# A change to a kernel

A Trainium2 kernel in raw Bass. Each change is traced through the code before it is run; then its result is given, and at the end why.

## The inputs

From the reference program:

~~~python
kernel_name = 'mk_decoder_preln_d1_seqx_r4_80fc40'
~~~

The reference program's inputs, by name, type and shape:

~~~text
x: float32 [8, 256, 512]
ctx_512: float32 [8, 256, 128]
L0_attn_Wq: float32 [512, 512]
L0_attn_Wkv: float32 [512, 256]
L0_attn_Wo: float32 [512, 512]
L0_attn_bo: float32 [512]
L0_ffn_gate_w: float32 [32, 512]
L0_ffn_gate_bias: float32 [32]
L0_ffn_w1: float32 [32, 512, 256]
L0_ffn_w2: float32 [32, 256, 512]
L0_ffn_w3: float32 [32, 512, 256]
L0_ffn_shared_gate: float32 [512, 512]
L0_ffn_shared_up: float32 [512, 512]
L0_ffn_shared_down: float32 [512, 512]
~~~

## The kernel

This version passes the check below. Parts that the changes do not touch are left out, as marked.

~~~python
import numpy as np
import concourse.bass as bass
from concourse import mybir
from contextlib import ExitStack
F32 = mybir.dt.float32
F32R = mybir.dt.float32r
BF16 = mybir.dt.bfloat16
U32 = mybir.dt.uint32
ALU = mybir.AluOpType
ACT = mybir.ActivationFunctionType
AX = mybir.AxisListType
P = 128
B, S, D = 8, 256, 512
N = B * S
NT = N // P
DC = D // P
H, KVH, HD = 16, 4, 32
REP = H // KVH
GLOB = 64
SQ = S - GLOB
XH, XKV, XD = 32, 8, 16
XREP = XH // XKV
NE, TOPK, F, CAP = 32, 4, 256, 128
# ... lines 24 to 27 left out
SPLIT_ROWS = 3 * HD
ALIBI_ROWS = 4
SHIFT_ROWS = 2
XSPLIT_ROWS = 6 * XD
EU = 5
FETCH = 8
RING = 6
XRING = 3
# ... lines 36 to 50 left out
def constants():
# ... lines 52 to 56 left out
    slope = ((2.0 ** -0.5) ** np.arange(1, H + 1)).astype(np.float32)
# ... lines 58 to 61 left out
    wide = np.ones((1, SQ), np.float32)
    q_rows = np.stack([-s_hi[:, None] * wide, -(slope - s_hi)[:, None] * wide, l_hi, lift - l_hi])
    k_rows = np.ones((SHIFT_ROWS + ALIBI_ROWS, 2, KVH, P), np.float32)
# ... lines 65 to 74 left out
    return {"c_masks": masks, "c_mats": mats, "c_qrows": q_rows.astype(np.float32), "c_krows": k_rows,
            "c_small": small, "c_token": token, "c_slots": slots}
def build(nc, x, ctx, wq, wkv, wo, bo, gw, gb, w1, w2, w3, sg, su, sd,
          c_masks, c_mats, c_qrows, c_krows, c_small, c_token, c_slots, out):
# ... lines 79 to 87 left out
    with st:
        xnd = dram("xnd", [N, D])
        slot_table = dram("slot_table", [NE * CAP, 2], U32)
        res = sb("res", [P, RING * 2 * D])
        gw_s = sb("gw_s", [P, DC, NE])
        ident = sb("ident", [P, P])
# ... lines 94 to 103 left out
        bo_s = sb("bo_s", [P, D])
        qs = sb("qs", [P, H, SQ], F32R)
        ks = sb("ks", [P, 2, KVH, P], F32R)
        ARENA = 35328
        arena = sb("arena", [P, ARENA + XRING * DC * S])
        xt3 = arena[:, ARENA:].rearrange("p (b c n) -> p b c n", b=XRING, c=DC)
        top = [0]
        def place(cols, dt=F32):
            a = arena[:, top[0]:top[0] + cols]
            top[0] += cols
            assert top[0] <= ARENA, top[0]
# ... lines 115 to 117 left out
        wq_s = place(DC * D).rearrange("p (c n) -> p c n", c=DC)
        wkv_s = place(DC * 2 * P).rearrange("p (c n) -> p c n", c=DC)
        wo_s = place(DC * D).rearrange("p (c n) -> p c n", c=DC)
        xn1, xn2 = place(2 * D), place(2 * D)
        xt_at = top[0]
        xt = place(DC * S).rearrange("p (c n) -> p c n", c=DC)
# ... lines 124 to 129 left out
        at = place(DC * S).rearrange("p (c n) -> p c n", c=DC)
        xn3 = place(2 * D)
        ox_at = top[0]
        qf = place(DC * SQ).rearrange("p (c n) -> p c n", c=DC)
        qh = place(DC * SQ, dt=F32R).rearrange("p (c n) -> p c n", c=DC)
        ql = place(DC * SQ, dt=F32R).rearrange("p (c n) -> p c n", c=DC)
        ox = arena[:, ox_at:ox_at + XKV * S]
        xr_at = top[0]
        xr = place(DC * S)
        xp = [place(DC * S // 2, dt=BF16) for _ in range(3)]
        kr = place(S)
        kp = [place(S // 2, dt=BF16) for _ in range(3)]
        qxs = place(XH * S // 2, dt=BF16).rearrange("p (h n) -> p h n", h=XH)
        kxs = [place(XKV * S // 2, dt=BF16).rearrange("p (h n) -> p h n", h=XKV) for _ in range(2)]
        vx = place(2 * XKV * 2 * XD).rearrange("p (t h c) -> p t h c", t=2, h=XKV)
        ex_at = top[0]
        ex = [place(512) for _ in range(4)]
# ... lines 147 to 152 stand in the diff
        ht_sh = place(DC * S).rearrange("p (c n) -> p c n", c=DC)
        th_sh = place(S)
        gate_sh, up_sh = place(S), place(S)
        down_sh = arena[:, top[0] - 2 * S:top[0]]
        assert top[0] == ARENA, top[0]
        nxh, nxl = sb("nxh", [XH, S], BF16), sb("nxl", [XH, S], BF16)
        nmx = sb("nmx", [H, SQ])
        nmh, nml = sb("nmh", [H, SQ], F32R), sb("nml", [H, SQ], F32R)
        stats = {n: (sb(f"bnst{n}", [P, 2, 6]), sb(f"mv{n}", [P, 2, 2]), sb(f"rstd{n}", [P, 2])) for n in (1, 2, 3)}
        shift = {n: sb(f"shift{n}", [P, 2]) for n in (1, 3)}
        power = sb("power", [P, 2])
        asum = sb("asum", [P, 2])
        mx = sb("mx", [P, 2 * H])
        mxx = sb("mxx", [P, 2 * XH])
        rd = sb("rd", [P, SQ])
# ... lines 168 to 182 left out
        seen = sb("seen", [P, NE])
# ... lines 184 to 188 left out
        top[0] = 0
        h13, h2 = [], []
        for r in range(EU):
            h13.append(place(2 * DC * F).rearrange("p (a c f) -> p a c f", a=2, c=DC))
            h2.append(place(2 * D).rearrange("p (c n) -> p c n", c=2))
        xgt = [place(D).rearrange("p (c n) -> p c n", c=DC) for r in range(2)]
        th_e = [place(F) for r in range(2)]
        he = [place(F) for r in range(2)]
        hte = [place(2 * P).rearrange("p (c n) -> p c n", c=2) for r in range(2)]
        ye = [place(D) for r in range(2)]
        fetched = [place(D) for r in range(FETCH)]
        assert top[0] <= attention_top
        iw = sb("iw", [P, NE * 2], U32)
        pt, qa, qx, va, vb = ps("pt", 1024), ps("qa", 1024), ps("qx", 1024), ps("va", 512), ps("vb", 512)
        abank = [qa[:, 0:512], qa[:, 512:1024]]
        xbank = [qx[:, 0:512], qx[:, 512:1024]]
        quad = abank + xbank
# ... lines 206 to 212 stand in the diff
            wo_done c_t c_hi c_rem c_mid c_split vx_ready kxs_in n_t n_hi n_rem n_mid n_split
            qxs1_in qxs2_in xs_unit x_max xm_t x_rows xshift_in xst_unit xe_ready xpv_done ox_ready xo_t x2
            xnd_out t3_t xt3_ready g_mm gl_ready g_t th_ready chosen dve iw_in
            pos_t slot_ready sdat_ready init_out sc_out
            sh_gu sh_th sh_free sh_sig sh_ga sh_h sh_down sh_added
            xe_t xe_tr up_done th_done ga_done h_done ht_t ht_ready down_done y_ready""".split()
        s = {n: sem(n) for n in names}
        final_out = [sem(f"final_out{b}") for b in range(B)]
        late_in = {b: sem(f"x{b}_in") for b in range(RING, B)}
        wg_in = [sem(f"wg_in{r}") for r in range(EU)]
# ... lines 223 to 225 left out
        def tile(b, t, n=1):
            at_ = b % RING * (2 * D) + t * D
            return res[:, at_:at_ + n * D]
# ... lines 229 to 256 left out
        def hold(engine, semaphore, count):
            if isinstance(count, int):
# ... lines 259 to 263 left out
            engine.wait_ge(s["const_ready"], 1)
# ... lines 265 to 275 left out
        def query_half(engine, half, m, part):
            engine.dma_start(qxs[m:XSPLIT_ROWS:6, half * XHH:half * XHH + XHH],
                             xp[part][:, half * 2 * S:half * 2 * S + 2 * S]).then_inc(s[f"qxs{half + 1}_in"], 16)
# ... lines 279 to 282 left out
        def _(sp):
            def go(dst, src, signal):
                sp.dma_start(dst, src).then_inc(s[signal], 16)
            rows = x.rearrange("b (u p) d -> p (b u) d", p=P)
            out_rows = out.rearrange("b (u p) d -> p (b u) d", p=P)
            def tokens(b):
                return tile(b, 0, 2).rearrange("p (t d) -> p t d", t=2)
            def expert_in(e):
                r = e % EU
                for a, w in enumerate((w1, w3)):
# ... lines 293 to 315 stand in the diff
                    hold(sp, s["c_t"], k)
                    hold(sp, s["vx_ready"], k)
                    go(ctx_s.rearrange("p (t n) -> p t n", t=2),
                       ctx[bass.ds(k, 1)].rearrange("o (t p) n -> p (o t) n", p=P), "ctx_in")
                    hold(sp, s["k_split"], k + 1)
                    for m, part in enumerate((kh, kl, kh)):
                        for blk, j0 in enumerate((P, GLOB)):
                            go(ks[m:SPLIT_ROWS:3, blk].bitcast(F32), part.bitcast(F32)[:, j0:j0 + P], "ks_in")
# ... lines 324 to 329 stand in the diff
                       xn3.rearrange("p (t d) -> p t d", t=2), "xnd_out")
                if a:
                    sp.wait_ge(s["c_split"], k + 1)
                    if k >= 2:
                        sp.wait_ge(s["xst_unit"], k * XU - XU)
                    for m, part in enumerate((0, 1, 0, 1, 2, 0)):
                        go(kxs[k % 2][m:XSPLIT_ROWS:6], kp[part], "kxs_in")
                if k + 1 in late_in:
                    sp.wait_ge(final_out[k + 1 - RING], 16)
                    sp.dma_start(tokens(k + 1), rows[:, 2 * k + 2:2 * k + 4]).then_inc(late_in[k + 1], 16)
                if k == B:
                    sp.wait_ge(s["n_t"], B)
                    sp.wait_ge(s["vx_ready"], B)
                    for e in range(3):
                        expert_in(e)
                if x:
                    hold(sp, s["x_rows"], k)
                    go(qxs[96:97], nxh[:], "xshift_in")
                    go(qxs[97:98], nxl[:], "xshift_in")
                if a:
                    hold(sp, s["m_rows"], k + 1)
                    go(qs[100:101].bitcast(F32), nmh[:].bitcast(F32), "shift_in")
                    go(qs[101:102].bitcast(F32), nml[:].bitcast(F32), "shift_in")
                    if x:
                        sp.wait_ge(s["xst_unit"], k * XU - XU // 2)
                    for m, part, signal in Q_ROWS:
                        sp.wait_ge(s[signal], k + 1)
                        query_half(sp, 0, m, part)
                    if x:
                        sp.wait_ge(s["xst_unit"], k * XU)
                    for m, part, _ in Q_ROWS[:3]:
                        query_half(sp, 1, m, part)
            sp.wait_ge(s["t3_t"], B * 2)
            sp.wait_ge(s["xnd_out"], B * 16)
            for e in range(3, EU):
                expert_in(e)
            for b in range(POOLED // 6, B):
                sp.wait_ge(s["sh_added"], b * 2 + 2)
                sp.dma_start(out_rows[:, b * 2:b * 2 + 2], tokens(b)).then_inc(final_out[b], 16)
            for e in range(EU, NE):
                sp.wait_ge(s["down_done"], e - EU + 1)
                expert_in(e)
        @block.gpsimd
        def _(pool):
            def norm_scale(n, count):
                pool.wait_ge(s[f"ln{n}_stats"], count)
                nc.gpsimd.tensor_tensor(stats[n][2][:], stats[n][1][:, :, 1], power[:], ALU.pow
                                        ).then_inc(s[f"ln{n}_rstd"], 1)
            def norm_shift(n, count):
# ... lines 379 to 398 stand in the diff
                if up:
                    n = hiddens_before(i)
                    nc.gpsimd.tensor_scalar(th_sh, th_sh, 1.0, None, ALU.add).then_inc(s["sh_sig"], 1)
                    pool.wait_ge(s["sh_sig"], n + 1)
                    nc.gpsimd.tensor_tensor(th_sh, th_sh, gate_sh, ALU.mult).then_inc(s["sh_ga"], 1)
                    pool.wait_ge(s["sh_ga"], n + 1)
                    if m == 0:
                        pool.wait_ge(s["sh_down"], b * 2)
                    nc.gpsimd.tensor_tensor(ht_sh[:, m, :], th_sh, up_sh, ALU.mult).then_inc(s["sh_h"], 1)
                else:
                    nc.gpsimd.tensor_tensor(tile(b, m), tile(b, m), down_sh, ALU.add).then_inc(s["sh_added"], 1)
                    if m == 1:
                        pool.wait_ge(s["sh_added"], b * 2 + 2)
                        pool.dma_start(out.rearrange("b (u p) d -> p (b u) d", p=P)[:, b * 2:b * 2 + 2],
                                       tile(b, 0, 2).rearrange("p (t d) -> p t d", t=2)
                                       ).then_inc(final_out[b], 16)
# ... lines 415 to 420 stand in the diff
                    op.then_inc(s["bo_added"], 1)
                for v in range(XU):
                    for i in pieces_ending(k, v):
                        shared_out(i)
                if n:
                    norm_scale(1, k + 2)
                    norm_shift(1, k + 2)
                if a:
                    norm_scale(2, k + 1)
                if x:
                    norm_scale(3, k)
                    norm_shift(3, k)
                if g:
                    pool.wait_ge(s["slot_ready"], k - 1)
                    if isinstance(k, int) and k == 2:
                        pool.wait_ge(s["init_out"], 16)
                    nc.gpsimd.tensor_copy(sdat[:, :, 0].rearrange("p (t k) -> p t k", t=2),
                                          token[:, bass.ds(k * 2 - 4, 2)].unsqueeze(2).broadcast_to([P, 2, TOPK])
                                          ).then_inc(s["sdat_ready"], 1)
                    hold(pool, s["sdat_ready"], k - 1)
                    for c in range(2 * TOPK):
                        nc.gpsimd.indirect_dma_start(
                            slot_table, bass.IndirectOffsetOnAxis(ap=slot_u[:, c:c + 1], axis=0), sdat[:, c, :], None,
# ... lines 444 to 449 left out
            pool.dma_start(iw[:].rearrange("p (e c) -> p e c", c=2), slot_table.rearrange("(e p) c -> p e c", p=CAP)
# ... lines 451 to 475 left out
        def _(act):
            def copy(dst, src, signal, func=ACT.Copy, **kw):
                nc.scalar.activation(dst, src, func, **kw).then_inc(s[signal], 1)
            def norm_apply(n, b, dst):
                act.wait_ge(s[f"ln{n}_shift"], b + 1)
                for t in range(2):
                    op = nc.scalar.activation(dst[:, t * D:t * D + D], tile(b, t), ACT.Identity,
                                              bias=shift[n][:, t:t + 1], scale=stats[n][2][:, t:t + 1])
                op.then_inc(s[f"xn{n}"], 1)
            def token_sums(b, part=None):
                for p in range(3) if part is None else [part]:
                    if p == 0:
                        act.wait_ge(s["xn1"], b + 1)
                    if p < 2:
                        copy(junk, xn1[:, p * D:p * D + D], "abs_sum", ACT.Abs, accum_out=asum[:, p:p + 1])
# ... lines 491 to 510 stand in the diff
                if up:
                    n = hiddens_before(i)
                    act.wait_ge(s["sh_gu"], n + 1)
                    act.wait_ge(s["sh_h"], n)
                    act.wait_ge(s["sh_added"], downs_before(i))
                    nc.scalar.activation(th_sh, bank[:, 0:S], ACT.Tanh, scale=0.5)
                    nc.scalar.activation(gate_sh, bank[:, 0:S], ACT.Copy, scale=0.5)
                    copy(up_sh, bank[:, S:2 * S], "sh_free")
                else:
                    act.wait_ge(s["sh_down"], downs_before(i) + 1)
                    act.wait_ge(s["sh_h"], hiddens_before(i))
                    act.wait_ge(s["sh_added"], downs_before(i))
                    copy(down_sh, bank, "sh_free")
            def shared_tanh(i):
                if piece(i)[1]:
# ... lines 526 to 528 left out
                    copy(th_sh, bank_of(i)[:, 0:S], "sh_th", ACT.Tanh, scale=0.5)
            @pipelined(act)
            def _(k, a, x, g, n):
                if a:
                    act.wait_ge(s["cw_t"], k + 1)
                    copy(cwb, qa[:, 0:S], "cwb_ready", scale=float(HD) ** -0.5)
                    act.wait_ge(s["k_t"], k + 1)
                    act.wait_ge(s["ks_in"], k * 96)
                    nc.scalar.activation(kh, va[:, 0:S], ACT.Copy)
                    copy(vt, va[:, S:2 * S], "vt_ready")
                    act.wait_ge(s["q_scaled"], k + 1)
                    copy(qh, qf, "q_hi")
                if g:
# ... lines 542 to 545 left out
                    norm_apply(3, k - 2, xn3)
                def third_out(t):
# ... lines 548 to 550 left out
                    copy(xt3[:, (k - 2) % XRING, :, t * P:t * P + P],
                         pt[:, 0:512].rearrange("p (c n) -> p c n", c=DC), "xt3_ready")
                for v in range(XU):
                    if a and v == AT_CONTEXT - 3:
                        act.wait_ge(s["v_t"], k + 1)
                        copy(vs, va[:, 0:3 * P].rearrange("p (s n) -> p s n", s=3), "v_ready")
                    if a and v == AT_CONTEXT + 1:
                        act.wait_ge(s["c_t"], k + 1)
                        copy(kp[0], va[:, 0:S], "c_hi")
                    if a and v == AT_CONTEXT + 3:
                        act.wait_ge(s["c_rem"], k + 1)
                        copy(kp[1], kr, "c_mid")
# ... lines 563 to 566 left out
                    if g and v == AT_LOGITS + DC:
# ... lines 568 to 570 left out
                        copy(gl[:], vb[0:NE, 0:S], "gl_ready")
                    if g and v == AT_LOGITS + DC + 2:
# ... lines 573 to 575 left out
                        copy(sc[:], vb[:, S:S + 2 * NE].rearrange("p (t e) -> p t e", t=2), "th_ready", ACT.Tanh,
# ... lines 577 to 583 left out
                def cross(v):
# ... lines 585 to 587 left out
                    copy(ex[v % 4], xbank[v % 2], "xe_ready", ACT.Exp, scale=float(XD) ** -0.5)
                    if v % 8 == 1 and v > 8:
                        pair_out(v // 8 - 1)
                def pair_out(pair):
                    act.wait_ge(s["xpv_done"], k * XW - XW + pair * 4 + 4)
                    copy(ox[:, pair * 512:pair * 512 + 512], vb[:, :], "ox_ready")
                def tokens_out():
                    act.wait_ge(s["x_t"], k + 2)
                    copy(xt, qa[:].rearrange("p (c n) -> p c n", c=DC), "xt_ready")
# ... lines 597 to 599 left out
                for j in range(AU):
                    if a:
                        act.wait_ge(s["st_unit"], k * AU + j + 1)
                        if j >= 4:
                            act.wait_ge(s["pv_done"], k * KVH + (j - 4) // 2 + 1)
                        copy(e4[j % 4], abank[j % 2], "e_ready", ACT.Exp)
                    if x:
                        cross(LEAD + j)
                if n and not x:
                    norm_apply(1, k + 1, xn1)
                    token_sums(k + 1)
                if x:
                    for v in range(LEAD + AU, XU):
                        cross(v)
                        if n and v == 15:
                            norm_apply(1, k + 1, xn1)
                        if n and v == 16:
                            token_sums(k + 1, 0)
                            token_sums(k + 1, 1)
                        if n and v == 18:
                            token_sums(k + 1, 2)
# ... lines 621 to 631 left out
                if a:
                    act.wait_ge(s["ctx_in"], k * 16 + 16)
                    copy(vx[:, :, :, 0:XD], ctx_s.rearrange("p (t c h) -> p t h c", t=2, h=XKV), "vx_ready")
            def expert_tokens(e):
# ... lines 636 to 638 left out
                copy(xgt[e % 2], pt[:, 0:D].rearrange("p (c n) -> p c n", c=DC), "xe_tr")
# ... lines 640 to 642 left out
            for e in range(NE):
# ... lines 644 to 646 left out
                copy(th_e[e % 2], abank[e % 2][:, 0:F], "th_done", ACT.Tanh, scale=0.5)
# ... lines 648 to 652 left out
                copy(hte[e % 2], va[:, 0:2 * P].rearrange("p (c n) -> p c n", c=2), "ht_ready")
        @block.vector
        def _(dve):
# ... lines 656 to 671 left out
            def norm_apply(n, b, dst):
                _, mv, rstd = stats[n]
                dve.wait_ge(s[f"ln{n}_rstd"], b + 1)
                for t in range(2):
                    by_dim = dst[:, t * D:t * D + D].rearrange("p (c d h) -> p c h d", c=DC, d=XD)
                    op = v_.tensor_scalar(by_dim, tile(b, t).rearrange("p (c h d) -> p c h d", c=DC, d=XD),
                                          mv[:, t, 0:1], rstd[:, t:t + 1], ALU.subtract, ALU.mult)
                op.then_inc(s[f"xn{n}"], 1)
            def token_weights(b):
# ... lines 681 to 683 left out
                for t in range(2):
                    op = v_.tensor_scalar(dg[:, t * P:t * P + P], ident[:], asum[:, t:t + 1], None, ALU.mult)
                op.then_inc(s["diag"], 1)
            def choose():
                link(v_.tensor_scalar(sc[:], sc[:], 0.5, 0.5, ALU.mult, ALU.add))
                link(v_.tensor_tensor(scb[:], sc[:], gb_s[:].unsqueeze(1).broadcast_to([P, 2, NE]), ALU.add))
# ... lines 690 to 694 left out
                other = gs[:].unsqueeze(2).broadcast_to([P, 2, GRP, GRP])
                own = gs[:].unsqueeze(3).broadcast_to([P, 2, GRP, GRP])
                v_.tensor_tensor(gt[:], other, own, ALU.is_gt)
                link(v_.tensor_tensor(eq[:], other, own, ALU.is_equal))
                link(v_.tensor_tensor(eq[:], eq[:], first.unsqueeze(1).broadcast_to([P, 2, GRP, GRP]), ALU.mult))
# ... lines 700 to 703 left out
                link(v_.tensor_tensor(by_group, by_group, sel[:].unsqueeze(3).broadcast_to([P, 2, GRP, EPG]),
# ... lines 705 to 712 left out
                link(v_.tensor_tensor(oh[:], iota.unsqueeze(1).unsqueeze(1).broadcast_to([P, 2, TOPK, NE]),
                                      idf[:].unsqueeze(3).broadcast_to([P, 2, TOPK, NE]), ALU.is_equal))
# ... lines 715 to 717 left out
                link(v_.tensor_tensor(ohs[:], oh[:], sc[:].unsqueeze(2).broadcast_to([P, 2, TOPK, NE]), ALU.mult))
# ... lines 719 to 722 left out
                link(v_.scalar_tensor_tensor(wgt[:], sck[:], 2.0, tot[:].unsqueeze(2).broadcast_to([P, 2, TOPK]),
                                             ALU.mult, ALU.mult))
            def take_slots(k):
# ... lines 726 to 728 left out
                link(v_.tensor_tensor(pos[:], count[:, 0:2 * NE].rearrange("p (t e) -> p t e", t=2),
                                      seen[:].unsqueeze(1).broadcast_to([P, 2, NE]), ALU.add))
                v_.tensor_tensor(seen[:], seen[:], count[:, 2 * NE:3 * NE], ALU.add)
                link(v_.tensor_tensor(ohs[:], oh[:], pos[:].unsqueeze(2).broadcast_to([P, 2, TOPK, NE]), ALU.mult))
                link(v_.reduce_sum(posk[:], ohs[:], AX.X))
                link(v_.tensor_scalar(drop[:], posk[:], CAP - 0.5, 1e6, ALU.is_gt, ALU.mult))
                link(v_.scalar_tensor_tensor(slot[:], idf[:], float(CAP), posk[:], ALU.mult, ALU.add))
                link(v_.tensor_tensor(slot[:], slot[:], drop[:], ALU.add))
                v_.tensor_copy(sdat[:, :, 1].bitcast(F32), wgt[:].rearrange("p t k -> p (t k)"))
                v_.tensor_copy(slot_u[:], slot[:].rearrange("p t k -> p (t k)")).then_inc(s["slot_ready"], 1)
            dve.wait_ge(s["x_in"], 16)
            dve.wait_ge(s["const_ready"], 1)
# ... lines 741 to 746 stand in the diff
                bank = bank_of(i)
                if up:
                    n = hiddens_before(i)
                    dve.wait_ge(s["sh_th"], n - hiddens_before(POOLED) + 1)
                    v_.scalar_tensor_tensor(gate_sh, th_sh, 1.0, bank[:, 0:S], ALU.add, ALU.mult
                                            ).then_inc(s["sh_ga"], 1)
                    dve.wait_ge(s["sh_ga"], n + 1)
                    if m == 0:
                        dve.wait_ge(s["sh_down"], b * 2)
                    v_.scalar_tensor_tensor(ht_sh[:, m, :], gate_sh, 0.5, bank[:, S:2 * S], ALU.mult, ALU.mult
# ... lines 757 to 761 left out
            def _(k, a, x, g, n):
# ... lines 763 to 766 left out
                def queries():
                    dve.wait_ge(s["q_t"], k + 1)
                    dve.wait_ge(s["cwb_ready"], k + 1)
                    v_.tensor_tensor(qf, qa[:].rearrange("p (c n) -> p c n", c=DC)[:, :, 0:SQ],
                                     cwb[:, GLOB:S].unsqueeze(1).broadcast_to([P, DC, SQ]), ALU.mult
# ... lines 772 to 781 left out
                def self_max(u):
                    q, blk = u // 2, u % 2
                    dve.wait_ge(s["s_unit"], k * AU + u + 1)
                    v_.reduce_max(mx[:, blk * H + q * 4:blk * H + q * 4 + 4],
# ... lines 786 to 803 left out
                                self_max(AT_SELF.index(v))
                    dve.wait_ge(s["xm_t"], k)
                    dve.wait_ge(s["xshift_in"], k * 32 - 32)
                    link(v_.tensor_scalar(nxh[:], vb[0:XH, 0:S], -1.0, None, ALU.mult))
                    v_.scalar_tensor_tensor(nxl[:], vb[0:XH, 0:S], -1.0, nxh[:], ALU.mult, ALU.subtract
                                            ).then_inc(s["x_rows"], 1)
                else:
                    if a:
                        queries()
                        queries_low()
# ... lines 814 to 819 stand in the diff
                    dve.wait_ge(s["shift_in"], k * 32)
                    link(v_.tensor_scalar(nmx[:, 0:P], pt[0:H, 0:P], -1.0, None, ALU.mult))
                    link(v_.scalar_tensor_tensor(nmx[:, P - GLOB:P], pt[0:H, 256:256 + GLOB], -1.0,
                                                 nmx[:, P - GLOB:P], ALU.mult, ALU.min))
                    link(v_.tensor_scalar(nmx[:, P:SQ], pt[0:H, 256 + GLOB:256 + P], -1.0, None, ALU.mult))
                    link(v_.tensor_copy(nmh[:], nmx[:]))
                    v_.tensor_tensor(nml[:], nmx[:], nmh[:].bitcast(F32), ALU.subtract).then_inc(s["m_rows"], 1)
                if x and not a:
                    shared_out(POOLED)
                if g:
                    if not x:
# ... lines 831 to 838 left out
                if a:
                    for q in range(KVH):
                        dve.wait_ge(s["pv_done"], k * KVH + q + 1)
# ... lines 842 to 845 left out
                        if n and q == 0:
                            if k == 0:
                                dve.wait_ge(s["x_in"], RING * 16)
# ... lines 849 to 856 left out
                    for t in range(2):
                        dve.wait_ge(s["wo_done"], k * 2 + t + 1)
                        link(v_.tensor_tensor(tile(k, t), tile(k, t), qa[:, t * D:t * D + D], ALU.add))
# ... lines 860 to 862 left out
                    norm_apply(2, k, xn2)
                def cross_out(w):
# ... lines 865 to 869 left out
                    link(v_.tensor_tensor(tmp[:, 0:heads * XD].rearrange("p (h c) -> p h c", c=XD), o[:, :, 0:XD],
                                          rx[:, 0:heads].unsqueeze(2).broadcast_to([P, heads, XD]), ALU.mult))
                    cols = tile(k - 1, w % 2, tiles).rearrange(
                        "p (t d) -> p t d", d=D)[:, :, half * (D // 2):half * (D // 2) + D // 2]
# ... lines 874 to 916 left out
                    weigh_out(e - 1)
            weigh_out(NE - 1)
        @block.tensor
        def _(pe):
            mm, tr = nc.tensor.matmul, nc.tensor.transpose
            def transpose_norm(src, dst, signal, tiles=(0, 1)):
                for t in tiles:
                    for c in range(DC):
                        op = tr(dst[:, c * S + t * P:c * S + t * P + P], src[:, t * D + c * P:t * D + c * P + P],
                                ident[:])
# ... lines 927 to 932 stand in the diff
                b, up, m = piece(i)
                bank = bank_of(i)
                if c == 0:
                    if i == 0:
                        pe.wait_ge(s["shared_in"], 3 * 16)
                    if i >= 1:
                        wait_evicted(pe, i - 1 if i < POOLED else i - 2)
                    if up:
                        pe.wait_ge(s["xt3_ready"], 2 * b + 2)
                    else:
                        pe.wait_ge(s["sh_h"], b * DC + DC)
                if up:
                    w, part = ((sg_s, 0), (su_s, 1))[c // DC]
# ... lines 946 to 949 left out
                else:
                    cols = slice(c // DC * S, c // DC * S + S)
                    op = mm(bank[:, cols], ht_sh[:, c % DC, m * P:m * P + P], sd_s[:, c % DC, cols],
# ... lines 953 to 955 left out
            def shared_piece(i):
# ... lines 957 to 960 left out
                else:
                    wait_evicted(pe, i - 2)
                    pe.wait_ge(s["sh_h"], b * DC + DC)
                    for c in range(DC):
                        op = mm(bank_of(i), ht_sh[:, c, m * P:m * P + P], sd_s[:, c, :], start=c == 0, stop=c == DC - 1)
                    op.then_inc(s["sh_down"], 1)
            @pipelined(pe)
            def _(k, a, x, g, n):
                if a:
                    pe.wait_ge(s["diag"], k + 1)
                    pe.wait_ge(s["xt_ready"], k + 1)
                    for t in range(2):
                        op = mm(qa[:, t * P:t * P + P], ones[:], dg[:, t * P:t * P + P], start=True, stop=True)
                    op.then_inc(s["cw_t"], 1)
# ... lines 975 to 982 stand in the diff
                                    start=c == 0, stop=c == DC - 1)
                    op.then_inc(s["k_t"], 1)
                def third_norm(t):
                    if t == 0:
                        pe.wait_ge(s["xn3"], k - 1)
                        pe.wait_ge(s["x2"], k * 3 - 3)
                    else:
                        pe.wait_ge(s["xt3_ready"], 2 * k - 3)
                    for c in range(DC):
                        op = tr(pt[:, c * P:c * P + P], xn3[:, t * D + c * P:t * D + c * P + P], ident[:])
                    op.then_inc(s["t3_t"], 1)
                def logits(c):
                    if c == 0:
                        pe.wait_ge(s["xt3_ready"], 2 * k - 2)
                        pe.wait_ge(s["ox_ready"], k * 4 - 4)
                    op = mm(vb[0:NE, 0:S], gw_s[:, c, :], xt3[:, (k - 2) % XRING, c, :], start=c == 0,
                            stop=c == DC - 1)
                    if c == DC - 1:
                        op.then_inc(s["g_mm"], 1)
                def logits_back():
                    hold(pe, s["gl_ready"], k - 1)
                    for t in range(2):
                        op = tr(vb[:, S + t * NE:S + t * NE + NE], gl[:, t * P:t * P + P], ident[0:NE, 0:NE])
                    op.then_inc(s["g_t"], 1)
# ... lines 1007 to 1012 stand in the diff
                    if ch == DC - 1:
                        op.then_inc(s["q_t"], 1)
                def values():
                    pe.wait_ge(s["vt_ready"], k + 1)
                    pe.wait_ge(s["k_split"], k + 1)
                    for m, t0 in enumerate((0, P, GLOB)):
                        op = tr(va[:, m * P:m * P + P], vt[:, t0:t0 + P], ident[:])
                    op.then_inc(s["v_t"], 1)
                def context():
                    pe.wait_ge(s["v_ready"], k + 1)
                    pe.wait_ge(s["ctx_in"], k * 16 + 16)
                    for t in range(2):
                        op = tr(va[:, t * P:t * P + P], ctx_s[:, t * P:t * P + P], ident[:])
                    op.then_inc(s["c_t"], 1)
                def self_scores(u):
# ... lines 1028 to 1033 stand in the diff
                    rows = SPLIT_ROWS + ALIBI_ROWS
                    if u >= 2:
                        pe.wait_ge(s["s_max"], k * AU + u - 1)
                    mm(abank[u % 2], identb[:], masks[:, blk, :], start=True, stop=False)
                    for h in range(4):
                        op = mm(abank[u % 2][:, h * P:h * P + P], qs[0:rows, q * 4 + h, blk * GLOB:blk * GLOB + P],
                                ks[0:rows, blk, q, :], start=False, stop=h == 3)
                    op.then_inc(s["s_unit"], 1)
                if x:
                    if a:
                        for ch in range(DC):
                            if AT_QUERY[ch] < 0:
                                queries(ch)
                    if g and not (isinstance(k, int) and k == 2):
# ... lines 1048 to 1050 left out
                    for v in range(XU):
# ... lines 1052 to 1056 left out
                        for h in range(2):
                            op = mm(xbank[v % 2][:, h * S:h * S + S],
                                    qxs[0:XSPLIT_ROWS, query_at(kv * 4 + half * 2 + h), t * P:t * P + P],
                                    kxs[1 - k % 2][0:XSPLIT_ROWS, kv, :], start=True, stop=True)
# ... lines 1061 to 1092 left out
                    for t in range(2):
                        op = tr(vb[0:XH, t * P:t * P + P], mxx[:, t * XH:t * XH + XH], ident[:])
# ... lines 1095 to 1115 left out
                if a:
# ... lines 1117 to 1119 left out
                    tr(pt[0:H, 0:P], mx[:, 0:H], ident[:])
                    tr(pt[0:H, 256:256 + P], mx[:, H:2 * H], ident[:]).then_inc(s["m_t"], 1)
                if x and not a:
                    shared_piece(POOLED)
                def xkeyed(v):
# ... lines 1125 to 1128 left out
                    mm(xbank[v % 2], kxs[1 - k % 2][0:XSPLIT_ROWS + SHIFT_ROWS, kv, t * P:t * P + P],
                       qxs[0:XSPLIT_ROWS + SHIFT_ROWS, h:h + 3:2, :], start=True, stop=True).then_inc(s["xst_unit"], 1)
                def xweigh(w):
# ... lines 1132 to 1135 left out
                    for g4 in range(XREP):
                        at_ = g4 * 32
                        op = mm(vb[at_:at_ + 32, kv % 2 * S:kv % 2 * S + S], vx[:, t, kv, :],
# ... lines 1139 to 1145 left out
                def keyed(u):
# ... lines 1147 to 1149 left out
                    rows = SPLIT_ROWS + ALIBI_ROWS + SHIFT_ROWS
                    mm(abank[u % 2], identb[:], masks[:, 1 - blk, :], start=True, stop=False)
                    mm(abank[u % 2], ks[0:rows, blk, q, :], qs[0:rows, q * 4:q * 4 + 4, blk * GLOB:blk * GLOB + P],
                       start=False, stop=True).then_inc(s["st_unit"], 1)
                def weigh(q):
                    pe.wait_ge(s["e_ready"], k * AU + 2 * q + 2)
                    if q >= 1:
                        pe.wait_ge(s["at_ready"], k * KVH + q)
# ... lines 1158 to 1179 left out
                def project(t):
                    for q in range(DC):
                        op = mm(qa[:, t * D:t * D + D], at[:, q, t * P:t * P + P], wo_s[:, q, :],
                                start=q == 0, stop=q == DC - 1)
                    op.then_inc(s["wo_done"], 1)
                def cross_back(w):
                    half = w // 2
                    pe.wait_ge(s["ox_ready"], k * 4 - 4 + 2 * half + 2)
                    if w == 1:
                        pe.wait_ge(s["x2"], k * 3 - 3 + w)
                    for i, t in enumerate((w,) if w < 2 else (0, 1)):
                        for m in range(4):
                            at_, kv = i * 512 + m * P, half * 4 + m
# ... lines 1193 to 1198 stand in the diff
                        cross(v)
                for j in range(AU):
                    if a:
                        if j == 0:
                            pe.wait_ge(s["shift_in"], k * 32 + 32)
                            pe.wait_ge(s["c_rem"], k + 1)
                        keyed(j)
                    if x:
                        cross(LEAD + j)
                    if a and j % 2 == 0 and j >= 2:
                        weigh(j // 2 - 1)
                done = LEAD + AU
                if x:
                    cross(done)
                if a:
                    weigh(3)
                if x:
                    cross(done + 1)
                    cross(done + 2)
                    cross(done + 3)
# ... lines 1219 to 1224 stand in the diff
                if a:
                    project(1)
                if x:
                    for v in range(done + 5, XU):
                        cross(v)
                        if v == AT_OUT:
                            cross_back(0)
                        elif v == AT_OUT + 6:
                            cross_back(1)
                        if a and v == AT_NORM:
                            pe.wait_ge(s["xn2"], k + 1)
                            transpose_norm(xn2, pt, "n_t")
                        if n and v == AT_FIRST:
                            pe.wait_ge(s["xn1"], k + 2)
                            transpose_norm(xn1, qa, "x_t")
                    xweigh(XW - 1)
                elif a:
                    pe.wait_ge(s["xn2"], k + 1)
                    transpose_norm(xn2, pt, "n_t")
                    pe.wait_ge(s["xn1"], k + 2)
                    transpose_norm(xn1, qa, "x_t")
# ... lines 1246 to 1262 left out
            def bring(e):
# ... lines 1264 to 1266 left out
                rows = fetched[e % FETCH].rearrange("p (n c) -> p c n", c=DC)
                for c in range(DC):
                    op = tr(pt[:, c * P:c * P + P], rows[:, c, :], ident[:])
# ... lines 1270 to 1281 left out
            for e in range(NE):
# ... lines 1283 to 1296 left out
                for c in range(2):
                    op = tr(va[:, c * P:c * P + P], he[e % 2].rearrange("p (n c) -> p c n", c=2)[:, c, :], ident[:])
# ... lines 1299 to 1302 left out
def kernel(**inputs):
# ... lines 1304 to 1311 left out
    wq = given["L0_attn_Wq"].reshape(D, H // DC, DC, HD)
    given["L0_attn_Wq"] = wq.transpose(0, 2, 3, 1).reshape(D, D)
    wk, wv = given["L0_attn_Wkv"][:, :P], given["L0_attn_Wkv"][:, P:]
    wk = wk.reshape(D, KVH, HD).transpose(0, 2, 1).reshape(D, P)
# ... lines 1316 to 1322 left out
    o = nc.dram_tensor("out_0", (B, S, D), _mybir.dt.float32, kind="ExternalOutput").ap()
# ... lines 1324 to 1326 left out
~~~

## The check

Each version is built for the chip and then run in the instruction-level simulator with its race detector on. The run must end, and the outputs must be finite and agree with the reference within bounds. A version can fail by a data race, a semaphore race, a deadlock, NaN or inf, wrong values, a read of memory that it has not written, or a refusal by the build. The simulator fills memory that was never written with NaN and refuses most reads of bytes that still belong to an earlier tile. The race detector takes semaphore waits and drains, with what follows from them, as order. Queue order serves between TensorE's matmuls and transposes, except in the row-tile case below; on another engine it does not order a compute instruction's write after an earlier compute instruction's read, whatever the distance. It also counts as data races, when nothing orders them, two engines on one PSUM bank and 32-partition quadrant, reads included; two matmuls from different row tiles of one tiling mode into one bank and quadrant; and two Pool instructions in which different Q7 cores both read or both write the same 16 partitions, the cores being counted from each operand's start partition. A wait on an engine's compute instruction covers its earlier compute instructions. Most reads of SBUF or PSUM bytes last written under another tensor's name are refused, padding included.

## Change 1, to the kernel above

~~~diff
--- before.py
+++ after.py
@@ -147,6 +147,7 @@
         e4 = [arena[:, a:a + 512] for a in (xt_at, xt_at + 512, xr_at, xr_at + 512)]
         tmp, junk = place(D), place(D)
         attention_top = top[0]
+        sg_at = top[0]
         sg_s = place(DC * D).rearrange("p (c n) -> p c n", c=DC)
         su_s = place(DC * D).rearrange("p (c n) -> p c n", c=DC)
         sd_s = place(DC * D).rearrange("p (c n) -> p c n", c=DC)
@@ -206,7 +207,7 @@
         duo = [qa, qx]
         piece_bank = [pt[:, 512:1024], abank[0], pt[:, 512:1024], va[:, :]]
         xo_bank = [va[:, :], va[:, :], pt[:, :]]
-        names = """const_in const_moved const_ready clear x_in w_in shared_in ctx_in
+        names = """mats_in const_in ident_ready const_moved const_ready clear x_in wkv_in wq_in w_in shared_in ctx_in
             ln1_stats ln2_stats ln3_stats ln1_rstd ln2_rstd ln3_rstd ln1_shift ln3_shift xn1 xn2 xn3 abs_sum diag x_t xt_ready cw_t
             cwb_ready k_t k_split vt_ready v_t v_ready q_t q_scaled q_hi q_split
             bo_added ks_in qs_in s_unit s_max m_t m_rows shift_in st_unit e_ready pv_done at_ready
@@ -293,23 +294,26 @@
                     sp.dma_start(h13[r][:, a], w[e].rearrange("(p c) f -> p c f", c=DC)).then_inc(wg_in[r], 16)
                 sp.dma_start(h2[r], w2[e].rearrange("(p c) d -> p c d", c=2)).then_inc(wg_in[r], 16)
             go(tokens(0), rows[:, 0:2], "x_in")
-            go(xn3[:, 0:2 * P], c_mats, "const_in")
+            go(xn3[:, 0:2 * P], c_mats, "mats_in")
+            go(wkv_s, wkv.rearrange("(c p) n -> p c n", p=P), "wkv_in")
+            go(wq_s, wq.rearrange("(c p) n -> p c n", p=P), "wq_in")
+            go(arena[96:102, ex_at:ex_at + 2 * KVH * P].rearrange("p (a h n) -> p a h n", a=2, h=KVH), c_krows,
+               "const_in")
+            go(arena[96:100, sg_at:sg_at + H * SQ].rearrange("p (h n) -> p h n", h=H), c_qrows, "const_in")
             go(xr[:, 0:1024].rearrange("p (a n) -> p a n", a=2), c_masks, "const_in")
+            go(bo_s[:], bo.rearrange("(o n) -> o n", o=1).broadcast_to([P, D]), "const_in")
             go(small[:], c_small, "const_in")
             go(token[:], c_token, "const_in")
             go(gb_s[:], gb.rearrange("(o n) -> o n", o=1).broadcast_to([P, NE]), "const_in")
-            go(bo_s[:], bo.rearrange("(o n) -> o n", o=1).broadcast_to([P, D]), "const_in")
-            go(arena[96:102, ex_at:ex_at + 2 * KVH * P].rearrange("p (a h n) -> p a h n", a=2, h=KVH), c_krows,
-               "const_in")
-            go(arena[96:100, 0:H * SQ].rearrange("p (h n) -> p h n", h=H), c_qrows, "const_in")
-            sp.wait_ge(s["const_moved"], 1)
-            for dst, src in ((wkv_s, wkv), (wq_s, wq), (wo_s, wo), (gw_s[:], gw)):
-                go(dst, src.rearrange("(c p) n -> p c n", p=P), "w_in")
-            for b in range(1, RING):
-                go(tokens(b), rows[:, 2 * b:2 * b + 2], "x_in")
-            go(slot_table, c_slots, "init_out")
-            for dst, src in ((sg_s, sg), (su_s, su), (sd_s, sd)):
-                go(dst, src.rearrange("(c p) n -> p c n", p=P), "shared_in")
+            def later_loads():
+                for dst, src in ((wo_s, wo), (gw_s[:], gw)):
+                    go(dst, src.rearrange("(c p) n -> p c n", p=P), "w_in")
+                for b in range(1, RING):
+                    go(tokens(b), rows[:, 2 * b:2 * b + 2], "x_in")
+                go(slot_table, c_slots, "init_out")
+                sp.wait_ge(s["const_moved"], 1)
+                for dst, src in ((sg_s, sg), (su_s, su), (sd_s, sd)):
+                    go(dst, src.rearrange("(c p) n -> p c n", p=P), "shared_in")
             @pipelined(sp)
             def _(k, a, x, g, n):
                 if a:
@@ -324,6 +328,8 @@
                     hold(sp, s["q_split"], k + 1)
                     for m, part in enumerate((qh, qh, ql)):
                         go(qs[m:SPLIT_ROWS:3].bitcast(F32), part.bitcast(F32), "qs_in")
+                    if k == 0:
+                        later_loads()
                 if g:
                     hold(sp, s["xn3"], k - 1)
                     go(xnd[bass.ds(k * S - 2 * S, S)].rearrange("(t p) d -> p t d", p=P),
@@ -379,20 +385,18 @@
                 hold(pool, s[f"ln{n}_rstd"], count)
                 nc.gpsimd.tensor_tensor(shift[n][:], shift[n][:], stats[n][2][:], ALU.mult
                                         ).then_inc(s[f"ln{n}_shift"], 1)
+            nc.gpsimd.memset(power[:], -0.5)
             nc.gpsimd.memset(ones[:], 1.0)
             nc.gpsimd.memset(onesb[:], 1.0)
             nc.gpsimd.memset(seen[:], 0.0)
-            nc.gpsimd.memset(vx, 1.0).then_inc(s["clear"], 1)
-            for n, (place_, value) in enumerate(((qxs[96:P], 0.0), (kxs[0][96:P], 0.0), (kxs[0][96:98], 1.0),
-                                                 (kxs[1][96:P], 0.0), (kxs[1][96:98], 1.0))):
-                pool.wait_ge(s["clear"], n + 1)
-                nc.gpsimd.memset(place_, value).then_inc(s["clear"], 1)
-            pool.wait_ge(s["clear"], 6)
-            pool.wait_ge(s["const_moved"], 1)
-            nc.gpsimd.memset(power[:], -0.5).then_inc(s["const_ready"], 1)
+            nc.gpsimd.memset(vx, 1.0).then_inc(s["const_ready"], 1)
             pool.wait_ge(s["const_ready"], 1)
             norm_scale(1, 1)
             norm_shift(1, 1)
+            for n, (place_, value) in enumerate(((kxs[0][96:P], 0.0), (kxs[0][96:98], 1.0), (kxs[1][96:P], 0.0),
+                                                 (kxs[1][96:98], 1.0))):
+                nc.gpsimd.memset(place_, value).then_inc(s["clear"], 1)
+                pool.wait_ge(s["clear"], n + 1)
             def shared_out(i):
                 b, up, m = piece(i)
                 pool.wait_ge(s["sh_free"], i + 1)
@@ -415,6 +419,8 @@
             @pipelined(pool)
             def _(k, a, x, g, n):
                 if a:
+                    if k == 0:
+                        pool.wait_ge(s["const_moved"], 1)
                     pool.wait_ge(s["xn1"], k + 1)
                     for t in range(2):
                         op = nc.gpsimd.tensor_tensor(tile(k, t), tile(k, t), bo_s[:], ALU.add)
@@ -491,20 +497,21 @@
                         act.wait_ge(s["abs_sum"], b * 3 + p + 1)
                     else:
                         copy(asum[:], asum[:], "abs_sum", ACT.Exp, scale=-1.0)
-            act.wait_ge(s["const_in"], 8 * 16)
-            nc.scalar.activation(ident[:], xn3[:, 0:P], ACT.Copy)
+            act.wait_ge(s["const_ready"], 1)
+            act.wait_ge(s["mats_in"], 16)
+            copy(ident[:], xn3[:, 0:P], "ident_ready")
+            norm_apply(1, 0, xn1)
+            token_sums(0)
+            act.wait_ge(s["x_t"], 1)
+            copy(xt, qa[:].rearrange("p (c n) -> p c n", c=DC), "xt_ready")
+            act.wait_ge(s["const_in"], 7 * 16)
             nc.scalar.activation(identb[:], xn3[:, 0:P], ACT.Copy)
             nc.scalar.activation(trib[:], xn3[:, P:2 * P], ACT.Copy)
             nc.scalar.activation(masks[:], xr[:, 0:1024].rearrange("p (a n) -> p a n", a=2), ACT.Copy)
             nc.scalar.activation(ks[96:102], arena[96:102, ex_at:ex_at + 2 * KVH * P].rearrange(
                 "p (a h n) -> p a h n", a=2, h=KVH), ACT.Copy)
-            nc.scalar.activation(qs[96:100], arena[96:100, 0:H * SQ].rearrange("p (h n) -> p h n", h=H), ACT.Copy
-                                 ).then_inc(s["const_moved"], 1)
-            act.wait_ge(s["const_ready"], 1)
-            norm_apply(1, 0, xn1)
-            token_sums(0)
-            act.wait_ge(s["x_t"], 1)
-            copy(xt, qa[:].rearrange("p (c n) -> p c n", c=DC), "xt_ready")
+            nc.scalar.activation(qs[96:100], arena[96:100, sg_at:sg_at + H * SQ].rearrange("p (h n) -> p h n", h=H),
+                                 ACT.Copy).then_inc(s["const_moved"], 1)
             def shared_copies(i):
                 b, up, m = piece(i)
                 bank = bank_of(i)
@@ -741,6 +748,7 @@
             norm_tile(1, 0, 0)
             link(norm_tile(1, 0, 1))
             norm_stats(1)
+            dve.wait_ge(s["ident_ready"], 1)
             token_weights(0)
             def shared_out(i):
                 b, up, m = piece(i)
@@ -814,6 +822,8 @@
                         context_rem()
                         context_low()
                 if a:
+                    if k == 0:
+                        dve.wait_ge(s["const_moved"], 1)
                     for u in range(len(AT_SELF) if x else 0, AU):
                         self_max(u)
                     dve.wait_ge(s["m_t"], k + 1)
@@ -927,6 +937,7 @@
                 if 1 in tiles:
                     op.then_inc(s[signal], 1)
             pe.wait_ge(s["const_ready"], 1)
+            pe.wait_ge(s["ident_ready"], 1)
             pe.wait_ge(s["xn1"], 1)
             transpose_norm(xn1, qa, "x_t")
             def shared_step(i, c):
@@ -975,8 +986,8 @@
                     pe.wait_ge(s["at_ready"], k * KVH)
                     if g:
                         pe.wait_ge(s["x2"], k * 3 - 4)
-                    if isinstance(k, int) and k == 0:
-                        pe.wait_ge(s["w_in"], 4 * 16)
+                    if k == 0:
+                        pe.wait_ge(s["wkv_in"], 16)
                     for half in range(2):
                         for c in range(DC):
                             op = mm(va[:, half * S:half * S + S], wkv_s[:, c, half * P:half * P + P], xt[:, c, :],
@@ -1007,6 +1018,8 @@
                 def queries(ch):
                     if ch == 0:
                         pe.wait_ge(s["cwb_ready"], k + 1)
+                        if k == 0:
+                            pe.wait_ge(s["wq_in"], 16)
                     for c in range(DC):
                         op = mm(qa[:, ch * S:ch * S + SQ], wq_s[:, c, ch * P:ch * P + P], xt[:, c, GLOB:S],
                                 start=c == 0, stop=c == DC - 1)
@@ -1028,6 +1041,8 @@
                     if u == 0:
                         pe.wait_ge(s["ks_in"], k * 96 + 96)
                         pe.wait_ge(s["qs_in"], k * 48 + 48)
+                        if k == 0:
+                            pe.wait_ge(s["const_moved"], 1)
                         if k in FIRST_PIECE and k > 2:
                             wait_evicted(pe, FIRST_PIECE[k] + 1)
                     q, blk = u // 2, u % 2
@@ -1193,6 +1208,8 @@
                             op = tr(xo_bank[w][:, at_:at_ + P], ox[:, kv * S + t * P:kv * S + t * P + P], ident[:])
                     op.then_inc(s["xo_t"], 1)
                 if x:
+                    if k == 1:
+                        pe.wait_ge(s["clear"], 4)
                     pe.wait_ge(s["xshift_in"], k * 32)
                     pe.wait_ge(s["vx_ready"], k)
                     for v in range(LEAD):
@@ -1219,6 +1236,8 @@
                 if a:
                     pe.wait_ge(s["at_ready"], k * KVH + KVH)
                     pe.wait_ge(s["e_ready"], k * AU + AU)
+                    if k == 0:
+                        pe.wait_ge(s["w_in"], 2 * 16)
                     project(0)
                 if x:
                     cross(done + 4)
~~~

### Trace

1. The hunks, in order.
- `sg_at` names the start of `sg_s`.
- New semaphores `mats_in`, `ident_ready`, `wkv_in`, `wq_in`.
- Sync: `c_mats`, `wkv`, `wq` get their own semaphores. `const_in` has 7 DMAs. `c_qrows` is staged at `sg_at`. `later_loads` holds `w_in` (2), `x_in` (5), `init_out`, `shared_in` (3).
- Sync loop: `later_loads()` at k == 0, after the `qs_in` DMAs.
- Pool: `power` is set first, `const_ready` moves to the `vx` memset, the memset of `qxs[96:P]` goes, the four `kxs` memsets follow `norm_shift(1, 1)`, and `clear` ends at 4.
- Pool loop: `const_moved` before the `bo_s` add.
- Scalar: the `ident` copy and first norm come before the constant copies.
- Vector: `ident_ready`, and `const_moved` at k == 0.
- Tensor: `ident_ready`, `wkv_in`, `wq_in`, `const_moved`, `clear` >= 4 at k == 1, `w_in` >= 32.

2. Semaphore counts. `const_in`: `c_krows`, `c_qrows`, `c_masks`, `bo`, `c_small`, `c_token`, `gb` make 7 x 16 = 112, the value Scalar waits for. `mats_in`, `wkv_in`, `wq_in` have one DMA each and waits at 16. `w_in` has two, wait 32. `shared_in` keeps three, wait 48. All printed waits are full counts.

3. Can `x_in` >= 16 on Vector be met by a later token DMA? The five later ones now sit behind `hold(sp, s["q_split"], k + 1)`. A split of queries follows `q_scaled`, which `queries()` on Vector raises after `dve.wait_ge(s["x_in"], 16)`. At that wait only `tokens(0)` has been issued. The second wait is `RING * 16` = 96 = 1 + 5 DMAs.

4. Does `later_loads` form a cycle? It waits on `const_moved`. Scalar raises that after `x_t` >= 1 and `const_in` >= 112. `x_t` needs `const_ready`, `ident_ready`, `xn1`, none of which needs the Sync loop. `x_in` >= 96 is waited at k == 0, q == 0, after `pv_done`; `later_loads` needs only `q_split` 1 and earlier holds. `w_in` is waited before `project(0)`, later still. Sync reaches all of these first.

5. Staging at `sg_at`. `H * SQ` = 16 x 192 = 3072 columns; `sg_s` and `su_s` span 4096. The access is inside them, on the tensor `arena`. Scalar's `qs[96:100]` copy reads it after 112 and raises `const_moved`; `sp.wait_ge(s["const_moved"], 1)` stands before the `shared_in` DMAs that overwrite it. Columns from 0 are now free for the early `wq_s` load.

6. The constant copies now run later; who overwrites their sources meanwhile?
- `xn3[:, 0:256]`: next written by `norm_apply(3, k - 2, xn3)` on Scalar at k = 2. Before it Scalar passes `st_unit` at k = 0, raised by Tensor after its `const_moved` wait at u == 0, so the reads are complete.
- `xr[:, 0:1024]`: `e4[2]`, `e4[3]` are written by Scalar after `st_unit` >= 3, the same chain. Other writers of `xr` at k == 0 are in lines left out; the Vector branch that holds `context_low()` ends before the new wait. The query pieces `xp` go out at k = 0 after `m_rows`, and `xn2`/`n_t` follow `wo_done`, which follows Tensor's wait. The printed lines give no early writer.
- `ex_at` rows 96:102: `cross(v)` on Scalar writes `ex` from k = 1 only.

7. Readers of moved constants. `identb`, `masks`, `ks[96:102]`, `qs[96:100]`: first printed read in `self_scores(0)`, behind `pe.wait_ge(s["const_moved"], 1)`. `bo_s`: Pool waits at k == 0. `token`: Pool at k = 2. `gb_s`, `small`: `choose` on Vector, after its k == 0 wait. `ident`: Vector and Tensor wait on `ident_ready`; Scalar's second read of `xn3[:, 0:P]` follows `mats_in`. `gw_s`: `logits` at k = 2, after the `w_in` wait at k = 0. `init_out` keeps its wait.

8. The `ks_in` and `qs_in` DMAs write rows `m:96:3`, up to 95. Scalar's copies write rows 96 to 101 and 96 to 99. `shift_in` writes `qs` rows 100 and 101. The rows are disjoint.

9. The removed memset of `qxs[96:P]`. Printed readers take `qxs[0:96]` and, in `xkeyed`, `qxs[0:98]`. `query_half` writes rows `m:96:6`. Rows 96 and 97 come from `go(qxs[96:97], nxh[:], ...)` and `go(qxs[97:98], nxl[:], ...)`: `nxh` is [32, 256], a row of `qxs` is 32 x 256, so each row is filled whole. Tensor waits `xshift_in` >= k x 32, 32 at k = 1 and 256 at k = 8, before `cross`. Rows 98 to 127 have no printed reader. The old `clear` chain also ordered the memset before those DMAs; with no memset nothing is left to order.

10. `kxs` memsets. Each raises `clear` and Pool waits n + 1 before the next: 1, 2, 3, 4. So `[96:98]` = 1 lands after `[96:P]` = 0 in both buffers. Reader `xkeyed` takes `kxs[1 - k % 2][0:98]`, `kxs[0]` at k = 1, behind `clear` >= 4; later trips inherit it. The earlier score loop reads rows 0:96 only, which `kxs_in` DMAs write. One incrementer, every value waited.

11. Pool neighbours and Q7 cores. The Trainium skill, GPSIMD Engine Reference, warns that consecutive Pool instructions are no barrier between cores. The detector counts cores from each operand's start partition. The first memset, `kxs[0][96:P]`, starts at partition 96: core 0 writes 96 to 111, core 1 writes 112 to 127. It used to be preceded by `pool.wait_ge(s["clear"], n + 1)`, covering the `vx` memset. Now the wait comes after it. What precedes it?

12. `pool.wait_ge(s["const_ready"], 1)` covers the five full memsets. `norm_scale(1, 1)` writes `rstd` on 128 partitions; `hold(pool, s["ln1_rstd"], 1)` in `norm_shift` covers it. Then `tensor_tensor(shift[n][:], shift[n][:], stats[n][2][:], ALU.mult).then_inc(s["ln1_shift"], 1)` writes from partition 0, so cores 6 and 7 write partitions 96 to 127.

13. Is anything between that multiply and the memset? `norm_shift` ends with the multiply; the loop's first statement is `nc.gpsimd.memset(place_, value)`. Pool has no wait on `ln1_shift`; Scalar waits on it, but no chain returns to Pool before the memset. So core 6 writing partitions 96 to 111 for `shift[1]` and core 0 writing the same partitions for `kxs[0]` are unordered, as are cores 7 and 1 on 112 to 127. The bytes differ, yet the check's rule names the same 16 partitions written by different cores. In the passing version every memset at partition 96 had a `clear` wait before it, and `clear` >= 6 after the last.

14. After the loop, `clear` >= 4 is waited before the `bo_s` add, so that side is ordered. The wait on `clear` >= 1 covers the multiply only after the first memset has run.

15. Weighing. Counts, cycles and first reads close on printed lines. The one fault found is the pair in step 13: two Pool writes by different cores to partitions 96 to 127 with no wait. It does not depend on timing and falls in the prologue, ahead of any unseen `xr` writer. The forecast is a data race, with the doubt being whether the detector applies the rule across different tensors.

Verdict before the run: it fails with a data race (chance of passing: 22 in 100).

### Result

The version failed with a data race.

~~~text
RaceCondition: Serialization hazard (Pool instruction with Q7 core 6 writing SBUF partitions 96-111 then Pool instruction with Q7 core 0 writing SBUF partitions 96-111): the earlier instruction is Pool instruction #12 and engine Pool is only synchronized with Pool instructions through #11 when the current instruction issues; two Q7 cores both reading, or both writing, the same 16 SBUF partitions at the same time can corrupt data and hang the Pool engine (seen on trn2 hardware). Make the Pool engine wait for the earlier instruction's completion before it issues the current one.
Earlier instruction:
I-597 :  PL TensorTensor wait:S[ln1_rstd]>=1 out=[dt.float32@shift1_set:[[2, 128], [1, 2]]] in=[dt.float32@shift1_set:[[2, 128], [1, 2]], dt.float32@rstd1_set:[[2, 128], [1, 2]]] op=AluOpType.mult  update:S[ln1_shift]++1
Current instruction:
I-598 :  PL Memset out=[dt.bfloat16@arena_set+7416320:[[76800, 32], [1, 2048]]] mode=Const constant=0  update:S[clear]++1
~~~

## Trying a fix

Step 13 found this fault. Pool instruction #12, I-597, is its `shift[1]` multiply: core 6 writes partitions 96-111. I-598 is its first `kxs[0][96:P]` memset, where core 0 writes them; Pool is synchronized only through #11. One wait on `ln1_shift` before the memset loop supplies the missing order.

~~~diff
--- before.py
+++ after.py
@@ -394,4 +394,5 @@
             norm_scale(1, 1)
             norm_shift(1, 1)
+            pool.wait_ge(s["ln1_shift"], 1)
             for n, (place_, value) in enumerate(((kxs[0][96:P], 0.0), (kxs[0][96:98], 1.0), (kxs[1][96:P], 0.0),
                                                  (kxs[1][96:98], 1.0))):
~~~

The multiply raises `ln1_shift` to 1 on completion, so the new wait orders it, and all earlier Pool work, before the first memset; the `clear` waits order the remaining memsets and the loop. Pool raises that semaphore itself, and its next increment comes after the wait, so neither a deadlock nor a semaphore race is added. The remaining risk is a hidden second fault: an early writer of `xr`, or a reader of moved constants, in left-out lines. The printed chains weigh against it. Chance of passing: 82 in 100.

The patched version passed the check.

The run confirms that the wait on `ln1_shift` removes the race and that no second fault showed in the simulator; the patched version was not run on a chip. The patch cures the fault. It gives up only the overlap of the first `kxs` memset with the multiply, and keeps the early norm and the later memsets. The printed lines show no other place to mend. The forecast left writers of `xr` in left-out lines open, as a risk.

## Why change 1 failed

The deciding rule comes from the check's description and the message: two Pool instructions in which different Q7 cores write the same 16 partitions need a wait or an explicit drain between them, even on different tensors. Before the change, a `clear` wait stood ahead of each memset from partition 96.

The message reports corruption and hangs seen on trn2. The Trainium skill, GPSIMD Engine Reference, agrees that consecutive Pool instructions are no barrier between cores.

The trace in hindsight. Step 13 decided it, built on steps 11 and 12, and it holds. The result settles step 15's doubt: the detector applies the rule across tensors, `shift1_set` against `arena_set`. The patched version adds only one wait, so the rest of the change passed the check as it stood. Steps 3 (where `q_split` is raised), 6 (writers of `xr`) and 7 (readers of `small`) rested on left-out lines.

To carry over. When Pool instructions are reordered, or a wait moves from before an instruction to after it, compare the operands' start partitions in each pair that no wait now separates, adjacent or not. Where different cores both write, or both read, the same 16 partitions, look for a Pool wait or an explicit drain that covers the earlier instruction's completion, even if the tensors differ.
